# A change to a kernel

A Trainium2 kernel in raw Bass for eight cores. Each change is traced through the code before it is run; then its result is given, and at the end why.

## The inputs

From the reference program:

~~~python
kernel_name = 'mk_recurrent_d1_jaxref_2048_8c30a0'
def setup_inputs(seed: int = 0):
    np.random.seed(seed)
    _w = jnp.asarray
    def _L0_attn_setup():
        import jax, jax.numpy as jnp
        import numpy as np
        B, S, H, D = (2, 4096, 16, 128)
        HID = H * D
        C = 128
        EPS = 1e-06
        key = jax.random.key(seed)
        ks = jax.random.split(key, 9)
        sc = 0.02
        w = lambda k: jax.random.normal(k, (HID, HID), jnp.float32) * sc
        return {'x': jax.random.normal(ks[0], (B, S, HID), jnp.float32), 'Wq': w(ks[1]), 'bq': jnp.zeros((HID,), jnp.float32), 'Wk': w(ks[2]), 'bk': jnp.zeros((HID,), jnp.float32), 'Wv': w(ks[3]), 'bv': jnp.zeros((HID,), jnp.float32), 'Wo': w(ks[4]), 'bo': jnp.zeros((HID,), jnp.float32)}
    _L0_attn_in = _L0_attn_setup()
    def _L0_ffn_setup():
        import jax, jax.numpy as jnp
        import numpy as np
        EPS = 1e-05
        key = jax.random.key(seed)
        k1, k2 = jax.random.split(key)
        B, S, D_IN, D_OUT = (8, 2048, 2048, 2048)
        x = jax.random.normal(k1, (B, S, D_IN), dtype=jnp.float32)
        W = jax.random.normal(k2, (D_IN, D_OUT), dtype=jnp.float32)
        ln_w = jnp.ones((D_IN,), dtype=jnp.float32)
        ln_b = jnp.zeros((D_IN,), dtype=jnp.float32)
        return {'x': x, 'W': W, 'ln_w': ln_w, 'ln_b': ln_b}
    _L0_ffn_in = _L0_ffn_setup()
    _d = {
        "L0_attn_x": _L0_attn_in["x"],
        "L0_attn_Wq": _L0_attn_in["Wq"],
        "L0_attn_bq": _L0_attn_in["bq"],
        "L0_attn_Wk": _L0_attn_in["Wk"],
        "L0_attn_bk": _L0_attn_in["bk"],
        "L0_attn_Wv": _L0_attn_in["Wv"],
        "L0_attn_bv": _L0_attn_in["bv"],
        "L0_attn_Wo": _L0_attn_in["Wo"],
        "L0_attn_bo": _L0_attn_in["bo"],
        "L0_ffn_W": _L0_ffn_in["W"],
        "L0_ffn_ln_w": _L0_ffn_in["ln_w"],
        "L0_ffn_ln_b": _L0_ffn_in["ln_b"],
    }
    _x0 = _d["L0_attn_x"]
    _d["L0_attn_x"] = jax.random.normal(jax.random.fold_in(jax.random.key(seed), 1), (8, 4096, 2048), dtype=_x0.dtype)
    del _x0
    return _d
~~~

## The kernel

This version passes the check below. Parts that the changes do not touch are left out, as marked.

~~~python
import numpy as np
import ml_dtypes
from contextlib import ExitStack
import concourse.bass as bass
import concourse.mybir as mybir
from concourse.bass_utils import run_bass_kernel_spmd
F32 = mybir.dt.float32
BF16 = mybir.dt.bfloat16
AF = mybir.ActivationFunctionType
ALU = mybir.AluOpType
AX = mybir.AxisListType.X
S = 4096
D = 2048
H = 16
T = 1024
NP = S // T
NT = D // 128
MT = T // 128
EPS_LN = 1e-5
EPS_AT = 1e-6
N_CORES = 8
NG = 160
QK0 = 32
# ... lines 24 to 37 stand in the diff
        turn.append(("g", g))
# ... lines 39 to 46 stand in the diff
TURN = turn_of_banks()
PLACE = {what: k for k, what in enumerate(TURN)}
def unit(p, h, s):
    return (p * H + h) * 2 + s
def slot_units(t):
    hh, r = divmod(t, 4)
# ... lines 53 to 61 left out
def build_nc():
    nc = bass.Bass("TRN2", target_bir_lowering=False, dynamic_dma_scratch_size=8192)
    x_in = nc.dram_tensor("x", [S, D], F32, kind="ExternalInput")
# ... lines 65 to 74 left out
    lnb_in = nc.dram_tensor("lnb", [128, NT], F32, kind="ExternalInput")
    identb_in = nc.dram_tensor("identb", [128, 128], BF16, kind="ExternalInput")
    maskb_in = nc.dram_tensor("maskb", [128, 128], BF16, kind="ExternalInput")
    wscf = nc.dram_tensor("wscf", [4, 128, 8192], BF16, kind="Internal")
    with ExitStack() as ctx:
        e_ = ctx.enter_context
        def sb(name, shape, dt, cx=None):
            return (cx or ctx).enter_context(nc.sbuf_tensor(name, shape, dt))
        ring = [sb(f"ring{i}", [128, 8192], BF16) for i in range(3)]
        state = sb("state", [128, D], F32)
        c_b = sb("c_b", [128, D], F32)
        sg = [sb(f"sg{i}", [128, 512], BF16) for i in range(8)]
        brow = [sb(f"brow{i}", [128, 512], F32) for i in range(2)]
        xy = [sb(f"xy{i}", [128, 512], F32) for i in range(4)]
        identb = sb("identb_s", [128, 128], BF16)
        maskb = sb("maskb_s", [128, 128], BF16)
        ones_b = sb("ones_b", [128, 128], BF16)
        ones_f = sb("ones_f", [128, 128], F32)
        bq = sb("bq", [128, NT], F32)
# ... lines 94 to 101 stand in the diff
        lst = [sb(f"lst{i}", [128, 4], F32) for i in range(2)]
        r2 = sb("r2", [128, 2 * MT], F32)
        eps_ln = sb("eps_ln", [128, 1], F32)
# ... lines 105 to 111 left out
        with ExitStack() as cx:
            tf = [sb(f"tf{i}", [128, 512], F32, cx) for i in range(2)]
            to = [sb(f"to{i}", [128, 512], F32, cx) for i in range(2)]
            with ExitStack() as cy:
                qh = [sb(f"qh{i}", [128, T], BF16, cy) for i in range(2)]
                kh = [sb(f"kh{i}", [128, T], BF16, cy) for i in range(2)]
# ... lines 118 to 124 left out
            with ExitStack() as cy:
                xln = [sb(f"xln{i}", [128, D], F32, cy) for i in range(2)]
                xn = [sb(f"xn{i}", [128, D], BF16, cy) for i in range(2)]
                big = [sb(f"big{i}", [128, NT * T], BF16, cy) for i in range(2)]
                with ExitStack() as cz:
                    stg = [sb(f"stg{i}", [128, D], F32, cz) for i in range(2)]
                    tern = [sb(f"tern{i}", [128, D], BF16, cz) for i in range(4)]
# ... lines 132 to 148 stand in the diff
        s_br = [sem(f"br{i}") for i in range(2)]
        s_stg = [sem(f"stg{i}") for i in range(2)]
# ... lines 151 to 157 stand in the diff
        s_kv = sem("kv")
        s_z = sem("z")
        s_out = sem("out")
        s_aseq = sem("aseq")
        s_evq = sem("evq")
# ... lines 163 to 175 stand in the diff
        s_vev = sem("vev")
        s_fev = sem("fev")
        s_oev = sem("oev")
        s_yd = sem("yd")
# ... lines 180 to 186 left out
        s_nrm = sem("nrm")
        s_bn = sem("bn")
        s_xn = sem("xn")
# ... lines 190 to 196 stand in the diff
            return big[(2 * p + 1) % 3]
        def blocks(ap):
            return ap.rearrange("p (j c) -> p j c", c=128)
# ... lines 200 to 213 stand in the diff
                        "p (i t) -> p i t", t=T)[:, :, m * 128:(m + 1) * 128],
                    in_=xn[g % 2][:, :]).then_inc(s_xt[g % 2], 16)
            def load_bias(p, e):
                k = p * 8 + e
                if 2 <= e < 6:
                    sync.wait_ge(s_vev, p * 32 + (e - 1) * 8)
                elif e >= 6:
                    sync.wait_ge(s_oev, p * 32 + (e - 5) * 8)
                elif p > 0:
                    sync.wait_ge(s_oev, (p - 1) * 32 + (e + 3) * 8)
                src = (bv_in, bo_in)[e // 4]
                n = e % 4
                sync.dma_start(
                    out=brow[k % 2][:, :],
                    in_=src[0:1, n * 512:(n + 1) * 512].broadcast_to([128, 512])
                    ).then_inc(s_br[k % 2], 16)
            def load_piece(a, second):
                n, q = divmod(a, 4)
                k = a + 16 * second
                if second:
                    if a < 2:
                        sync.wait_ge(s_abs, 15 + a)
                    else:
# ... lines 237 to 242 stand in the diff
            def store_piece(b):
                n, q = divmod(b, 4)
                sync.wait_ge(s_wp, b + 1)
                sync.dma_start(out=wscf[n, :, q * D:(q + 1) * D],
                               in_=wpr[b % 2][:, 0:D]).then_inc(s_wst[b % 2], 16)
            def load_xr(p, n, m):
# ... lines 249 to 315 stand in the diff
                p, ci = divmod(c, NCHUNK)
                sl = c % 3
                if c >= 3:
                    gpsimd.wait_ge(s_mm, 8 * (c - 2))
                if ci < 4:
                    src = wv_in[ci, :, :]
                elif ci < 12:
                    src = wqk_in[ci - 4, :, :]
                elif ci % 2 == 0:
                    n = (ci - 12) // 2
                    src = wscf[n, :, :]
                    if p == 0:
                        gpsimd.wait_ge(s_wst[0], 16 * (2 * n + 2))
                        gpsimd.wait_ge(s_wst[1], 16 * (2 * n + 2))
                else:
                    src = wo_in[(ci - 12) // 2, :, :]
# ... lines 332 to 335 left out
            def store_y(k):
                pn, m = divmod(k, 8)
                p, n = divmod(pn, 4)
                g = p * MT + m
                gpsimd.wait_ge(s_yd, k + 1)
# ... lines 341 to 357 stand in the diff
        @block.scalar
        def _(scalar):
            chain = 0
            def chained(i):
                nonlocal chain
                chain += 1
                i.then_inc(s_aseq, 1)
                scalar.wait_ge(s_aseq, chain)
            def ln_rs(g):
                i = g % 2
                p, m = divmod(g, MT)
                r2c = (p % 2) * MT + m
                scalar.wait_ge(s_bn, g + 1)
                chained(scalar.activation(lst[i][:, 0:1], mv[i][:, 1:2], AF.Ln,
                                          bias=eps_ln[:, :]))
                scalar.activation(lst[i][:, 1:2], lst[i][:, 0:1], AF.Exp, scale=-0.5)
                chained(scalar.activation(lst[i][:, 2:3], lst[i][:, 0:1], AF.Exp,
                                          scale=-1.0))
                chained(scalar.activation(lst[i][:, 3:4], mv[i][:, 1:2], AF.Ln,
                                          bias=eps_ln[:, :], scale=lst[i][:, 2:3]))
                scalar.activation(r2[:, r2c:r2c + 1], lst[i][:, 3:4], AF.Exp,
                                  scale=-0.5).then_inc(s_r, 1)
            def evict_qk(p, t):
                h, r = divmod(t, 4)
                j = p * 64 + t
                b = (bq, bk)[r // 2]
                scalar.wait_ge(s_mm, p * NG + QK0 + t + 1)
                bank = pj[PLACE["g", p * NG + QK0 + t] % 4]
                if j >= 2:
                    scalar.wait_ge(s_kq, j - 1)
                if p > 0 and t < 2:
                    scalar.wait_ge(s_yd, p * 32)
                scalar.activation(ee[j % 2][:, :], bank[:, :], AF.Exp,
                                  bias=b[:, h:h + 1])
                scalar.activation(er[j % 2][:, :], bank[:, :], AF.Relu,
                                  bias=b[:, h:h + 1]).then_inc(s_evq, 1)
            def recip_z(u):
                scalar.wait_ge(s_z, u + 1)
                if u > 0:
                    scalar.wait_ge(s_nrm, u)
# ... lines 398 to 402 left out
            def state_first(u, h):
                if u % 2 == 1:
                    scalar.wait_ge(s_st, u)
                elif u >= 32:
# ... lines 407 to 409 left out
                scalar.copy(kvb[u % 2][:, 0:128], state[:, h * 128:(h + 1) * 128]
                            ).then_inc(s_s0, 1)
            def state_rest(u):
                scalar.wait_ge(s_ch, u + 1)
                scalar.copy(kvb[u % 2][:, 128:512], ch[:, :]).then_inc(s_s13, 1)
            def attention(p, t):
                z, a, kv = slot_units(t)
                if z:
                    recip_z(unit(p, *z))
                if a:
# ... lines 420 to 425 stand in the diff
                                  accum_out=wstat[:, a:a + 1]).then_inc(s_abs, 1)
            def weigh_piece(b):
                q = b % 4
                scalar.wait_ge(s_ter, b + 1)
                for i in range(4):
                    k = q * 4 + i
                    last = scalar.activation(
                        wpr[b % 2][:, i * 512:(i + 1) * 512],
# ... lines 434 to 485 stand in the diff
            def chained(i):
                nonlocal chain
                chain += 1
                i.then_inc(s_vseq, 1)
# ... lines 490 to 507 stand in the diff
                k = p * 8 + n
                vector.wait_ge(s_mm, p * NG + n * 8 + m + 1)
                if m == 0:
                    vector.wait_ge(s_br[k % 2], 16 * (k // 2 + 1))
                c0 = m * D + n * 512
                vector.tensor_tensor(vbuf(p)[:, c0:c0 + 512],
                                     pj[PLACE["g", p * NG + n * 8 + m] % 4][:, :],
                                     brow[k % 2][:, :], ALU.add).then_inc(s_vev, 1)
            def finish_qk(p, t):
                h, r = divmod(t, 4)
# ... lines 518 to 526 left out
                vector.scalar_tensor_tensor(
                    dst[:, s * 512:(s + 1) * 512], ee[j % 2][:, :], 1.0,
                    er[j % 2][:, :], ALU.min, ALU.add).then_inc(s_kq, 1)
# ... lines 530 to 535 left out
            def mask(u):
# ... lines 537 to 539 left out
                vector.tensor_tensor(
                    blocks(am[u % 2][:, :]), blocks(pa[:, :]),
                    maskb[:, :].unsqueeze(1).broadcast_to([128, 4, 128]),
                    ALU.mult).then_inc(s_am, 1)
            def sum_k(u, p, h, s):
# ... lines 545 to 548 left out
                vector.tensor_tensor_scan(cum[:, :], k, k, kc[:, h:h + 1],
                                          ALU.add, ALU.bypass).then_inc(s_scan, 1)
# ... lines 551 to 558 left out
            def states(u, h):
# ... lines 560 to 568 left out
                vector.tensor_tensor(ch[:, 256:384], ch[:, 128:256], kv[:, 256:384],
                                     ALU.add).then_inc(s_ch, 1)
# ... lines 571 to 574 left out
            def normalise(u, p, h, s):
                vector.wait_ge(s_out, u + 1)
                vector.wait_ge(s_rz, u + 1)
                vector.tensor_tensor(
                    bass.AP(vbuf(p), s * 4 * D + h * 128,
                            [[NT * T, 128], [D, 4], [1, 128]]),
                    blocks(po[:, :]), blocks(rz[:, :]), ALU.mult).then_inc(s_nrm, 1)
            def attention(p, t):
                z, a, kv = slot_units(t)
                if a:
                    u = unit(p, *a)
                    k_tokens(u)
                    mask(u)
                    sum_k(u, p, *a)
                if z:
                    normalise(unit(p, *z), p, *z)
                if kv:
                    u = unit(p, *kv)
                    states(u, kv[0])
                    q_sum_k(u, *kv)
# ... lines 595 to 597 left out
            def threshold_out():
                tot = pj[PLACE["scale", 0] % 4]
                vector.wait_ge(s_scl, 1)
                vector.tensor_scalar(thr[:, 0:1], tot[:, 0:1], 0.5 / (D * D), None,
                                     ALU.mult)
                vector.tensor_scalar(thr[:, 1:2], tot[:, 0:1], -0.5 / (D * D), None,
                                     ALU.mult).then_inc(s_thr, 1)
            def ternary(b):
                n, q = divmod(b, 4)
                k = 16 + b
# ... lines 608 to 614 stand in the diff
                vector.scalar_tensor_tensor(
                    tern[q][:, :], stg[k % 2][:, :], thr[:, 0:1], tern[q][:, :],
                    ALU.is_gt, ALU.subtract).then_inc(s_ter, 1)
            def evict_f(p, n, m):
                j = (p * 4 + n) * 8 + m
                i = FO0 + n * 16 + m
                vector.wait_ge(s_mm, p * NG + i + 1)
                if j >= 2:
                    vector.wait_ge(s_silu, j - 1)
                if p == 0 and m == 0:
                    vector.wait_ge(s_cb, n + 1)
                r2c = (p % 2) * MT + m
                vector.scalar_tensor_tensor(
                    tf[j % 2][:, :], pj[PLACE["g", p * NG + i] % 4][:, :], r2[:, r2c:r2c + 1],
                    c_b[:, n * 512:(n + 1) * 512], ALU.mult, ALU.add
                    ).then_inc(s_fev, 1)
            def evict_o(p, n, m):
# ... lines 632 to 634 left out
                vector.wait_ge(s_mm, p * NG + i + 1)
                if m == 0:
                    vector.wait_ge(s_br[k % 2], 16 * (k // 2 + 1))
                if j >= 2:
                    vector.wait_ge(s_yd, j - 1)
                vector.tensor_tensor(to[j % 2][:, :],
                                     pj[PLACE["g", p * NG + i] % 4][:, :],
                                     brow[k % 2][:, :], ALU.add).then_inc(s_oev, 1)
                vector.wait_ge(s_oev, j + 1)
                vector.wait_ge(s_silu, j + 1)
                chained(vector.tensor_tensor(to[j % 2][:, :], to[j % 2][:, :],
                                             sg[m][:, :], ALU.mult))
                vector.wait_ge(s_xr[j % 4], 16 * (j // 4 + 1))
                vector.tensor_tensor(xy[j % 4][:, :], to[j % 2][:, :], xy[j % 4][:, :],
                                     ALU.add).then_inc(s_yd, 1)
            vector.memset(eps_ln[:, :], EPS_LN)
            vector.memset(eps_at[:, :], EPS_AT)
            vector.memset(ones_b[:, :], 1.0)
# ... lines 653 to 684 stand in the diff
                        if t == SCALE_SLOT:
# ... lines 686 to 704 stand in the diff
                k = PLACE[what]
                if k >= 4:
# ... lines 707 to 714 stand in the diff
                        p, i = divmod(n, NG)
                        if i < QK0:
                            tensor.wait_ge(s_vev, p * 32 + i + 1)
                        elif i < FO0:
                            tensor.wait_ge(s_evq, p * 64 + i - QK0 + 1)
                        elif (i - FO0) % 16 < 8:
                            tensor.wait_ge(
                                s_fev, p * 32 + (i - FO0) // 16 * 8 + i % 8 + 1)
                        else:
                            tensor.wait_ge(
                                s_oev, p * 32 + (i - FO0) // 16 * 8 + i % 8 + 1)
                return pj[k % 4]
            def wait_chunk(c, j):
                tensor.wait_ge(s_w[c % 3][j], 16 * (c // 3 + 1))
            def rows(p, i, c, src, m):
                bank = take_bank(("g", p * NG + i))
                for k in range(NT):
                    if i % 8 == 0 and k % 4 == 0:
                        wait_chunk(c, k // 4)
                    last = tensor.matmul(
                        bank[:, :], src(k, m), ring[c % 3][:, k * 512:(k + 1) * 512],
                        start=(k == 0), stop=(k == NT - 1))
                last.then_inc(s_mm, 1)
            def columns(p, h, r, c):
                bank = take_bank(("g", p * NG + QK0 + h * 4 + r))
# ... lines 740 to 742 left out
                for k in range(NT):
                    if h % 2 == 0 and r % 2 == 0 and k % 8 == 0:
                        wait_chunk(c, r + k // 8)
                    last = tensor.matmul(
# ... lines 747 to 750 left out
                last.then_inc(s_mm, 1)
            def scores(u, p, h, s):
# ... lines 753 to 756 left out
                for j in range(4):
                    c0 = s * 512 + j * 128
                    last = tensor.transpose(pxt[u % 2][:, j * 128:(j + 1) * 128],
                                            k[:, c0:c0 + 128], identb[:, :])
                last.then_inc(s_kt, 1)
                if u > 0:
                    tensor.wait_ge(s_am, u)
                for j in range(4):
                    c0 = s * 512 + j * 128
                    last = tensor.matmul(pa[:, j * 128:(j + 1) * 128],
                                         k[:, c0:c0 + 128], q[:, c0:c0 + 128],
                                         start=True, stop=True)
                last.then_inc(s_a, 1)
            def outer(u, p, h, s):
                tensor.wait_ge(s_kft, u + 1)
                for j in range(4):
                    v0 = (s * 4 + j) * D + h * 128
                    last = tensor.matmul(px[u % 2][:, j * 128:(j + 1) * 128],
# ... lines 775 to 777 left out
                last.then_inc(s_kv, 1)
            def outputs(u, p, h, s):
# ... lines 780 to 787 left out
                if u > 0:
                    tensor.wait_ge(s_nrm, u)
                for j in range(4):
                    c0 = s * 512 + j * 128
                    v0 = (s * 4 + j) * D + h * 128
                    tensor.matmul(po[:, j * 128:(j + 1) * 128],
                                  kvb[u % 2][:, j * 128:(j + 1) * 128],
                                  q[:, c0:c0 + 128], start=True, stop=False)
                    last = tensor.matmul(po[:, j * 128:(j + 1) * 128],
# ... lines 797 to 799 left out
                last.then_inc(s_out, 1)
            def attention(p, t):
                z, a, kv = slot_units(t)
                if z:
                    outputs(unit(p, *z), p, *z)
                if a:
                    scores(unit(p, *a), p, *a)
                if kv:
                    outer(unit(p, *kv), p, *kv)
            def ternary(t):
                if t == SCALE_SLOT:
                    bank = take_bank(("scale", 0))
# ... lines 812 to 835 stand in the diff
                    return xbuf(p)[:, c0:c0 + 128]
# ... lines 837 to 866 stand in the diff
    if "nc" not in _NC_CACHE:
        _NC_CACHE["nc"] = build_nc()
    return _NC_CACHE["nc"]
def kernel(L0_attn_x, L0_attn_Wq, L0_attn_bq, L0_attn_Wk, L0_attn_bk,
# ... lines 871 to 874 left out
    def colmajor16(v):
        return np.ascontiguousarray(
            np.asarray(v, dtype=np.float32).reshape(NT, 128).T)
    def tiles(w, width):
        w = np.asarray(w, dtype=np.float32).reshape(NT, 128, D // width, width)
        return np.ascontiguousarray(w.transpose(2, 1, 0, 3)).reshape(
            D // width, 128, NT * width)
# ... lines 882 to 906 left out
~~~

## The check

Each version is built for the chip and then run in the instruction-level simulator with its race detector on. The run must end, and the outputs must be finite and agree with the reference within bounds. A version can fail by a data race, a semaphore race, a deadlock, NaN or inf, wrong values, a read of memory that it has not written, or a refusal by the build. The simulator fills memory that was never written with NaN and refuses most reads of bytes that still belong to an earlier tile. The race detector takes semaphore waits and drains, with what follows from them, as order. Queue order serves between TensorE's matmuls and transposes, except in the row-tile case below; on another engine it does not order a compute instruction's write after an earlier compute instruction's read, whatever the distance. It also counts as data races, when nothing orders them, two engines on one PSUM bank and 32-partition quadrant, reads included; two matmuls from different row tiles of one tiling mode into one bank and quadrant; and two Pool instructions in which different Q7 cores both read or both write the same 16 partitions, the cores being counted from each operand's start partition. A wait on an engine's compute instruction covers its earlier compute instructions. Most reads of SBUF or PSUM bytes last written under another tensor's name are refused, padding included.

## Change 1, to the kernel above

~~~diff
--- before.py
+++ after.py
@@ -24,14 +24,23 @@
 FO0 = 96
 NCHUNK = 20
 LAST_SLOT = 68
-SCALE_SLOT = 15
+SCALE_SLOT = 20
 def tern_slot(b):
-    return 17 + (11 * b) // 4
-def c_slot(n):
-    return tern_slot(4 * n + 3) + 2
+    return 22 + (19 * b) // 4
 TERN_AT = {tern_slot(b): b for b in range(16)}
-C_AT = {c_slot(n): n for n in range(4)}
-B_AT = {c_slot(n) + 1: n for n in range(4)}
+B_AT = {tern_slot(4 * n + 3) + 3: n for n in range(4)}
+def abs_step(a):
+    return 17 + 2 * a if a < 7 else QK0 + 2 * (a - 7) + 1
+ABS_AT = {abs_step(a): a for a in range(16)}
+def ln_step(p, m):
+    if p == 0:
+        return FO0 + 16 * (2 + m // 4) + 2 + 4 * (m % 4)
+    return FO0 + 16 * (m // 2) + 8 + 4 * (m % 2)
+LN_AT = [{ln_step(p, m): (p + 1) * MT + m for m in range(MT)} if p + 1 < NP else {}
+         for p in range(NP)]
+def of_fo(i):
+    n, m = divmod(i - FO0, 16)
+    return n, m % 8, m >= 8
 def turn_of_banks():
     turn = []
     for g in range(NP * NG):
@@ -39,8 +48,6 @@
         t = g - QK0
         if t == SCALE_SLOT:
             turn.append(("scale", 0))
-        if t in C_AT:
-            turn.append(("c", C_AT[t]))
         if t in B_AT:
             turn.append(("b", B_AT[t]))
     return turn
@@ -94,8 +101,6 @@
         bk = sb("bk", [128, NT], F32)
         lnw = sb("lnw_s", [128, NT], F32)
         lnb = sb("lnb_s", [128, NT], F32)
-        lnb3 = sb("lnb3", [128, 3 * NT], BF16)
-        lnr = sb("lnr", [128, 2 * NT], F32)
         kc = sb("kc", [128, H], F32)
         bst = [sb(f"bst{i}", [128, 24], F32) for i in range(2)]
         mv = [sb(f"mv{i}", [128, 2], F32) for i in range(2)]
@@ -132,17 +137,19 @@
                 with ExitStack() as cz:
                     wpr = [sb(f"wpr{i}", [128, 2 * D], BF16, cz) for i in range(2)]
                 big.append(sb("big2", [128, NT * T], BF16, cy))
-        c3 = xy[0]
+                xfirst = xln + stg
         pj = [e_(nc.psum_tensor(f"pj{i}", [128, 512], F32)) for i in range(4)]
         px = [e_(nc.psum_tensor(f"px{i}", [128, 512], F32)) for i in range(2)]
-        pxt = [t.ap().bitcast(BF16) for t in px]
         pa = e_(nc.psum_tensor("pa", [128, 512], F32))
         po = e_(nc.psum_tensor("po", [128, 512], F32))
+        pxt = [t.ap().bitcast(BF16) for t in px]
+        ptr = pxt + [t.ap().bitcast(BF16) for t in (pa, po)]
         def sem(name):
             return e_(nc.semaphore(name))
+        s_id = sem("id")
         s_ini = sem("ini")
         s_w = [[sem(f"w{i}_{j}") for j in range(4)] for i in range(3)]
-        s_x = [sem(f"x{i}") for i in range(2)]
+        s_x = [sem(f"x{i}") for i in range(4)]
         s_xt = [sem(f"xt{i}") for i in range(2)]
         s_xr = [sem(f"xr{i}") for i in range(4)]
         s_ys = [sem(f"ys{i}") for i in range(4)]
@@ -151,7 +158,7 @@
         s_wst = [sem(f"wst{i}") for i in range(2)]
         s_mm = sem("mm")
         s_scl = sem("scl")
-        s_cmm = sem("cmm")
+        s_tr = sem("tr")
         s_bmm = sem("bmm")
         s_kt = sem("kt")
         s_a = sem("a")
@@ -163,13 +170,15 @@
         s_silu = sem("silu")
         s_abs = sem("abs")
         s_wp = sem("wp")
-        s_c3 = sem("c3")
+        s_xc = sem("xc")
         s_cb = sem("cb")
         s_lnz = sem("lnz")
         s_rz = sem("rz")
         s_s0 = sem("s0")
         s_s13 = sem("s13")
         s_r = sem("r")
+        s_pseq = sem("pseq")
+        s_acc = sem("acc")
         s_vseq = sem("vseq")
         s_vini = sem("vini")
         s_kq = sem("kq")
@@ -190,7 +199,7 @@
         s_ter = sem("ter")
         s_wsum = sem("wsum")
         s_thr = sem("thr")
-        INI_ALL = 6 * 16
+        INI_ALL = 5 * 16
         def xbuf(p):
             return big[(2 * p) % 3]
         def vbuf(p):
@@ -200,14 +209,27 @@
         block = e_(nc.Block())
         @block.sync
         def _(sync):
+            def load_first(m):
+                if m >= 4:
+                    sync.wait_ge(s_xn, m - 3)
+                sync.dma_start(out=xfirst[m % 4][:, :],
+                               in_=x_in[m * 128:(m + 1) * 128, :]
+                               ).then_inc(s_x[m % 4], 16)
             def load_x(g):
-                if g >= 2:
-                    sync.wait_ge(s_xn, g - 1)
+                if g == MT:
+                    sync.wait_ge(s_wst[0], 8 * 16)
+                    sync.wait_ge(s_wst[1], 8 * 16)
+                    sync.wait_ge(s_acc, 16)
+                if g % MT == 0:
+                    sync.wait_ge(s_nrm, g // MT * 32)
+                sync.wait_ge(s_xn, g - 1)
                 sync.dma_start(out=xln[g % 2][:, :],
                                in_=x_in[g * 128:(g + 1) * 128, :]
                                ).then_inc(s_x[g % 2], 16)
             def transpose_x(g):
                 p, m = divmod(g, MT)
+                if m == 0 and p > 1:
+                    sync.wait_ge(s_mm, (p - 1) * NG)
                 sync.wait_ge(s_xn, g + 1)
                 sync.dma_start_transpose(
                     out=xbuf(p)[:, :].rearrange(
@@ -237,6 +259,8 @@
                         sync.wait_ge(s_wst[a % 2], 16 * (a // 2))
                 elif a >= 2:
                     sync.wait_ge(s_abs, a - 1)
+                else:
+                    sync.wait_ge(s_xn, MT)
                 sync.dma_start(out=stg[k % 2][:, :],
                                in_=wf_in[n, :, q * D:(q + 1) * D]
                                ).then_inc(s_stg[k % 2], 16)
@@ -249,67 +273,55 @@
                 k = (p * 4 + n) * 8 + m
                 if k >= 4:
                     sync.wait_ge(s_ys[k % 4], 16 * (k // 4))
-                elif k == 0:
-                    sync.wait_ge(s_cb, 4)
                 g = p * MT + m
                 sync.dma_start(out=xy[k % 4][:, :],
                                in_=x_in[g * 128:(g + 1) * 128, n * 512:(n + 1) * 512]
                                ).then_inc(s_xr[k % 4], 16)
-            load_x(0)
-            load_x(1)
-            load_bias(0, 0)
-            load_bias(0, 1)
-            for m in range(MT):
-                transpose_x(m)
-                if m + 2 < MT:
-                    load_x(m + 2)
-            for p in range(NP):
-                if p == 0:
-                    for a in range(4):
-                        load_piece(a, 0)
-                load_bias(p, 2)
-                if p == 0:
-                    for a in range(4, 8):
-                        load_piece(a, 0)
-                load_bias(p, 3)
-                if p == 0:
-                    for a in range(8, 16):
-                        load_piece(a, 0)
-                load_bias(p, 4)
-                load_bias(p, 5)
-                if p == 0:
+            def ternary(i):
+                t = i - QK0
+                if i in ABS_AT and ABS_AT[i] >= 2:
+                    load_piece(ABS_AT[i], 0)
+                if i == 15:
+                    sync.wait_ge(s_mm, 14)
+                    load_piece(0, 0)
+                    load_piece(1, 0)
+                if t == SCALE_SLOT - 1:
                     load_piece(0, 1)
                     load_piece(1, 1)
-                    for b in range(16):
-                        store_piece(b)
-                        if b + 2 < 16:
-                            load_piece(b + 2, 1)
-                for n in range(4):
-                    for m in range(4):
+                if t - 1 in TERN_AT:
+                    store_piece(TERN_AT[t - 1])
+                if t - 2 in TERN_AT and TERN_AT[t - 2] + 2 < 16:
+                    load_piece(TERN_AT[t - 2] + 2, 1)
+            load_first(0)
+            load_first(1)
+            load_bias(0, 0)
+            load_first(2)
+            load_first(3)
+            load_bias(0, 1)
+            for m in range(4, MT):
+                load_first(m)
+            for p in range(NP):
+                for i in range(NG):
+                    if p == 0:
+                        ternary(i)
+                    if i in (8, 16, 24, 32):
+                        load_bias(p, i // 8 + 1)
+                    if i < FO0:
+                        continue
+                    n, m, o = of_fo(i)
+                    if not o and m < 4:
                         load_xr(p, n, m)
-                    g = (p + 1) * MT + 2 * n
-                    if p + 1 < NP:
-                        if n == 0:
-                            sync.wait_ge(s_nrm, (p + 1) * 32)
-                        if n == 0 and p == 0:
-                            sync.wait_ge(s_wst[0], 8 * 16)
-                            sync.wait_ge(s_wst[1], 8 * 16)
-                            sync.wait_ge(s_cmm, 4)
-                        load_x(g)
-                        load_x(g + 1)
-                    load_xr(p, n, 4)
-                    if p + 1 < NP:
-                        if n == 0 and p > 0:
-                            sync.wait_ge(s_mm, p * NG)
-                        transpose_x(g)
-                    for m in range(5, 8):
-                        load_xr(p, n, m)
-                    if p + 1 < NP:
-                        transpose_x(g + 1)
-                    if n < 2:
-                        load_bias(p, 6 + n)
-                    elif p + 1 < NP:
-                        load_bias(p + 1, n - 2)
+                    if o and 2 <= m < 6:
+                        load_xr(p, n, m + 2)
+                    if i + 5 in LN_AT[p]:
+                        load_x(LN_AT[p][i + 5])
+                    if i - 2 in LN_AT[p]:
+                        transpose_x(LN_AT[p][i - 2])
+                    if o and m == 7:
+                        if n < 2:
+                            load_bias(p, 6 + n)
+                        elif p + 1 < NP:
+                            load_bias(p + 1, n - 2)
         @block.gpsimd
         def _(gpsimd):
             def load_chunk(c):
@@ -341,17 +353,46 @@
                 gpsimd.dma_start(
                     out=y_out[g * 128:(g + 1) * 128, n * 512:(n + 1) * 512],
                     in_=xy[k % 4][:, :]).then_inc(s_ys[k % 4], 16)
-            for c in range(NP * NCHUNK + 2):
-                if c < NP * NCHUNK:
-                    load_chunk(c)
-                p, ci = divmod(c - 2, NCHUNK)
-                if c >= 3 and (ci - 1) % 2 == 1 and ci - 1 >= 13:
-                    store_y((p * 4 + (ci - 14) // 2) * 8 + 7)
-                if c >= 3 and ci == 0 and p > 0:
-                    store_y((p * 4 - 1) * 8 + 7)
-                if c >= 2 and ci >= 13 and ci % 2 == 1:
-                    for m in range(7):
-                        store_y((p * 4 + (ci - 13) // 2) * 8 + m)
+            chain = 0
+            def chained(i):
+                nonlocal chain
+                chain += 1
+                i.then_inc(s_pseq, 1)
+                gpsimd.wait_ge(s_pseq, chain)
+            def constants(b):
+                n, q = divmod(b, 4)
+                acc = c_b[:, n * 512:(n + 1) * 512]
+                gpsimd.wait_ge(s_ter, b + 1)
+                for i in range(4):
+                    k = q * 4 + i
+                    piece = tern[q][:, i * 512:(i + 1) * 512]
+                    if k == 0:
+                        op = gpsimd.tensor_scalar(acc, piece, lnb[:, 0:1], None, ALU.mult)
+                    else:
+                        op = gpsimd.scalar_tensor_tensor(
+                            acc, piece, lnb[:, k:k + 1], acc, ALU.mult, ALU.add)
+                    if i < 3:
+                        chained(op)
+                op.then_inc(s_acc, 1)
+                gpsimd.wait_ge(s_acc, b + 1)
+            load_chunk(0)
+            gpsimd.wait_ge(s_xn, 3)
+            load_chunk(1)
+            gpsimd.wait_ge(s_mm, 6)
+            load_chunk(2)
+            gpsimd.wait_ge(s_ini, INI_ALL)
+            for p in range(NP):
+                for i in range(NG):
+                    if p == 0 and i - 1 - QK0 in TERN_AT:
+                        constants(TERN_AT[i - 1 - QK0])
+                    c = p * NCHUNK + (i + 1) // 8 + 2
+                    if i % 8 == 7 and c < NP * NCHUNK:
+                        load_chunk(c)
+                    k = p * NG + i - 1
+                    if k > FO0 and (k % NG == NG - 1 or i - 1 >= FO0):
+                        n, m, o = of_fo(k % NG)
+                        if o:
+                            store_y((k // NG * 4 + n) * 8 + m)
             store_y(NP * 32 - 1)
             for i in range(4):
                 gpsimd.wait_ge(s_ys[i], 16 * (NP * 32 // 4))
@@ -420,6 +461,13 @@
                     state_first(unit(p, *a), a[0])
                 if kv:
                     state_rest(unit(p, *kv))
+            def silu(p, n, m):
+                j = (p * 4 + n) * 8 + m
+                scalar.wait_ge(s_fev, j + 1)
+                if j >= 8:
+                    scalar.wait_ge(s_yd, j - 7)
+                scalar.activation(sg[m][:, :], tf[j % 2][:, :], AF.Silu
+                                  ).then_inc(s_silu, 1)
             def abs_piece(a):
                 scalar.wait_ge(s_stg[a % 2], 16 * (a // 2 + 1))
                 scalar.activation(stg[a % 2][:, :], stg[a % 2][:, :], AF.Abs,
@@ -434,52 +482,54 @@
                         tern[q][:, i * 512:(i + 1) * 512], AF.Copy,
                         scale=lnw[:, k:k + 1])
                 last.then_inc(s_wp, 1)
-            def ternary(t):
+            def ternary(i):
+                t = i - QK0
+                if i in ABS_AT:
+                    abs_piece(ABS_AT[i])
                 if t - 1 in TERN_AT:
                     weigh_piece(TERN_AT[t - 1])
-                if t in C_AT:
-                    n = C_AT[t]
-                    scalar.wait_ge(s_cmm, n + 1)
-                    if n > 0:
-                        scalar.wait_ge(s_bmm, n)
-                    scalar.copy(c3[0:3, :], pj[PLACE["c", n] % 4][0:3, :]
-                                ).then_inc(s_c3, 1)
                 if t in B_AT:
                     n = B_AT[t]
                     scalar.wait_ge(s_bmm, n + 1)
                     scalar.copy(c_b[:, n * 512:(n + 1) * 512],
                                 pj[PLACE["b", n] % 4][:, :]).then_inc(s_cb, 1)
-            scalar.dma_start(out=identb[:, :], in_=identb_in[:, :]).then_inc(s_ini, 16)
+            def copy_x(m):
+                for half in range(2):
+                    scalar.wait_ge(s_tr, 2 * m + half + 1)
+                    last = scalar.copy(
+                        xbuf(0)[:, :].rearrange("p (i t) -> p i t", t=T)[
+                            :, half * 8:half * 8 + 8, m * 128:(m + 1) * 128],
+                        blocks(ptr[(2 * m + half) % 4][:, :]))
+                last.then_inc(s_xc, 1)
+            scalar.dma_start(out=identb[:, :], in_=identb_in[:, :]).then_inc(s_id, 16)
             scalar.dma_start(out=maskb[:, :], in_=maskb_in[:, :]).then_inc(s_ini, 16)
             scalar.dma_start(out=bq[:, :], in_=bq_in[:, :]).then_inc(s_ini, 16)
             scalar.dma_start(out=bk[:, :], in_=bk_in[:, :]).then_inc(s_ini, 16)
             scalar.dma_start(out=lnw[:, :], in_=lnw_in[:, :]).then_inc(s_ini, 16)
             scalar.dma_start(out=lnb[:, :], in_=lnb_in[:, :]).then_inc(s_ini, 16)
             scalar.wait_ge(s_vini, 1)
+            ln_rs(0)
+            ln_rs(1)
             for m in range(MT):
-                ln_rs(m)
+                copy_x(m)
+                if m + 2 < MT:
+                    ln_rs(m + 2)
             scalar.wait_ge(s_ini, INI_ALL)
-            for a in range(16):
-                abs_piece(a)
             for p in range(NP):
-                for t in range(64):
-                    evict_qk(p, t)
-                    attention(p, t)
+                for i in range(NG):
+                    t = i - QK0
+                    if QK0 <= i < FO0:
+                        evict_qk(p, t)
+                    if 0 <= t <= LAST_SLOT:
+                        attention(p, t)
+                    if i >= FO0:
+                        n, m, o = of_fo(i)
+                        if not o:
+                            silu(p, n, m)
                     if p == 0:
-                        ternary(t)
-                for n in range(4):
-                    for m in range(MT):
-                        j = (p * 4 + n) * 8 + m
-                        if n == 0 and 64 + m <= LAST_SLOT:
-                            attention(p, 64 + m)
-                        scalar.wait_ge(s_fev, j + 1)
-                        if j >= 8:
-                            scalar.wait_ge(s_yd, j - 7)
-                        scalar.activation(sg[m][:, :], tf[j % 2][:, :], AF.Silu
-                                          ).then_inc(s_silu, 1)
-                    if p + 1 < NP:
-                        ln_rs((p + 1) * MT + 2 * n)
-                        ln_rs((p + 1) * MT + 2 * n + 1)
+                        ternary(i)
+                    if i in LN_AT[p]:
+                        ln_rs(LN_AT[p][i])
         @block.vector
         def _(vector):
             chain = 0
@@ -490,18 +540,26 @@
                 vector.wait_ge(s_vseq, chain)
             def ln_stats(g):
                 i = g % 2
-                vector.wait_ge(s_x[i], 16 * (g // 2 + 1))
+                if g < MT:
+                    xs = xfirst[g % 4]
+                    vector.wait_ge(s_x[g % 4], 16 * (g // 4 + 1))
+                else:
+                    xs = xln[i]
+                    vector.wait_ge(s_x[i], 16 * (2 + (g - MT) // 2 + 1))
                 for j in range(4):
                     last = vector.bn_stats(bst[i][:, j * 6:(j + 1) * 6],
-                                           xln[i][:, j * 512:(j + 1) * 512])
+                                           xs[:, j * 512:(j + 1) * 512])
                 chained(last)
                 vector.bn_aggr(mv[i][:, :], bst[i][:, :]).then_inc(s_bn, 1)
             def ln_apply(g):
                 i = g % 2
+                xs = xfirst[g % 4] if g < MT else xln[i]
                 vector.wait_ge(s_r, g + 1)
-                if g >= 2:
-                    vector.wait_ge(s_xt[i], 16 * (g // 2))
-                vector.tensor_scalar(xn[i][:, :], xln[i][:, :], mv[i][:, 0:1],
+                if 2 <= g < MT + 2:
+                    vector.wait_ge(s_tr, 2 * (g - 1))
+                elif g >= MT + 2:
+                    vector.wait_ge(s_xt[i], 16 * ((g - MT) // 2))
+                vector.tensor_scalar(xn[i][:, :], xs[:, :], mv[i][:, 0:1],
                                      lst[i][:, 1:2], ALU.subtract, ALU.mult
                                      ).then_inc(s_xn, 1)
             def evict_v(p, n, m):
@@ -608,7 +666,7 @@
                 vector.wait_ge(s_stg[k % 2], 16 * (k // 2 + 1))
                 vector.wait_ge(s_thr, 1)
                 if n > 0:
-                    vector.wait_ge(s_cmm, n)
+                    vector.wait_ge(s_acc, b - 3)
                     vector.wait_ge(s_wp, b - 3)
                 chained(vector.tensor_scalar(tern[q][:, :], stg[k % 2][:, :],
                                              thr[:, 1:2], None, ALU.is_lt))
@@ -653,32 +711,29 @@
             vector.memset(ones_f[:, :], 1.0)
             vector.memset(kc[:, :], 0.0)
             vector.memset(state[:, :], 0.0).then_inc(s_vini, 1)
-            vector.wait_ge(s_vini, 1)
             ln_stats(0)
+            ln_stats(1)
             ln_apply(0)
             vector.wait_ge(s_ini, INI_ALL)
-            split = lnb3[:, :].rearrange("p (i c) -> p i c", c=3)
-            rest = [lnr[:, 0:NT], lnr[:, NT:2 * NT]]
-            chained(vector.tensor_copy(split[:, :, 0], lnb[:, :]))
-            chained(vector.tensor_tensor(rest[0], lnb[:, :], split[:, :, 0],
-                                         ALU.subtract))
-            chained(vector.tensor_copy(split[:, :, 1], rest[0]))
-            chained(vector.tensor_tensor(rest[1], rest[0], split[:, :, 1],
-                                         ALU.subtract))
-            vector.tensor_copy(split[:, :, 2], rest[1]).then_inc(s_vini, 1)
-            ln_stats(1)
-            ln_apply(1)
             for p in range(NP):
-                for n in range(4):
-                    for m in range(MT):
-                        if p == 0 and n == 0 and m + 2 < MT:
-                            ln_stats(m + 2)
-                        evict_v(p, n, m)
-                        if p == 0 and n == 0 and m + 2 < MT:
-                            ln_apply(m + 2)
-                for t in range(64):
-                    attention(p, t)
-                    finish_qk(p, t)
+                for i in range(NG):
+                    t = i - QK0
+                    if p == 0 and i + 2 < MT:
+                        ln_stats(i + 2)
+                    if p == 0 and i + 1 < MT:
+                        ln_apply(i + 1)
+                    if i < QK0:
+                        evict_v(p, i // 8, i % 8)
+                    if 0 <= t <= LAST_SLOT:
+                        attention(p, t)
+                    if QK0 <= i < FO0:
+                        finish_qk(p, t)
+                    if i >= FO0:
+                        n, m, o = of_fo(i)
+                        if o:
+                            evict_o(p, n, m)
+                        else:
+                            evict_f(p, n, m)
                     if p == 0:
                         if t == SCALE_SLOT - 1:
                             threshold()
@@ -686,19 +741,10 @@
                             threshold_out()
                         if t in TERN_AT:
                             ternary(TERN_AT[t])
-                for n in range(4):
-                    for m in range(MT):
-                        if n == 0 and 64 + m <= LAST_SLOT:
-                            attention(p, 64 + m)
-                        evict_f(p, n, m)
-                    g = (p + 1) * MT + 2 * n
-                    for m in range(MT):
-                        evict_o(p, n, m)
-                        if p + 1 < NP:
-                            if m == 0 or m == 4:
-                                ln_stats(g + m // 4)
-                            if m == 1 or m == 5:
-                                ln_apply(g + m // 4)
+                    if i in LN_AT[p]:
+                        ln_stats(LN_AT[p][i])
+                    if i - 1 in LN_AT[p]:
+                        ln_apply(LN_AT[p][i - 1])
         @block.tensor
         def _(tensor):
             def take_bank(what):
@@ -707,8 +753,6 @@
                     kind, n = TURN[k - 4]
                     if kind == "scale":
                         tensor.wait_ge(s_thr, 1)
-                    elif kind == "c":
-                        tensor.wait_ge(s_c3, n + 1)
                     elif kind == "b":
                         tensor.wait_ge(s_cb, n + 1)
                     else:
@@ -812,24 +856,28 @@
                     tensor.wait_ge(s_wsum, 1)
                     tensor.matmul(bank[:, 0:1], ones_f[:, :], wsum[:, :],
                                   start=True, stop=True).then_inc(s_scl, 1)
-                if t in C_AT:
-                    n = C_AT[t]
-                    bank = take_bank(("c", n))
-                    tensor.wait_ge(s_ter, 4 * n + 4)
-                    for k in range(NT):
-                        c0 = (k % 4) * 512
-                        last = tensor.matmul(bank[0:3, :], lnb3[:, k * 3:(k + 1) * 3],
-                                             tern[k // 4][:, c0:c0 + 512],
-                                             start=(k == 0), stop=(k == NT - 1))
-                    last.then_inc(s_cmm, 1)
                 if t in B_AT:
                     n = B_AT[t]
                     bank = take_bank(("b", n))
-                    tensor.wait_ge(s_c3, n + 1)
-                    tensor.matmul(bank[:, :], ones_f[0:3, :], c3[0:3, :],
+                    tensor.wait_ge(s_acc, 4 * n + 4)
+                    tensor.matmul(bank[:, :], ones_f[:, :],
+                                  c_b[:, n * 512:(n + 1) * 512],
                                   start=True, stop=True).then_inc(s_bmm, 1)
-            tensor.wait_ge(s_ini, INI_ALL)
-            tensor.wait_ge(s_vini, 2)
+            def transpose_x(m):
+                tensor.wait_ge(s_xn, m + 1)
+                if m >= 2:
+                    tensor.wait_ge(s_xc, m - 1)
+                for half in range(2):
+                    bank = ptr[(2 * m + half) % 4]
+                    for k in range(8):
+                        c0 = (half * 8 + k) * 128
+                        last = tensor.transpose(bank[:, k * 128:(k + 1) * 128],
+                                                xn[m % 2][:, c0:c0 + 128],
+                                                identb[:, :])
+                    last.then_inc(s_tr, 1)
+            tensor.wait_ge(s_vini, 1)
+            tensor.wait_ge(s_id, 16)
+            transpose_x(0)
             for p in range(NP):
                 def xtile(k, m):
                     c0 = k * T + m * 128
@@ -837,30 +885,33 @@
                 def otile(k, m):
                     c0 = m * D + k * 128
                     return vbuf(p)[:, c0:c0 + 128]
-                c0 = p * NCHUNK
-                for n in range(4):
-                    for m in range(MT):
-                        if n == 0:
-                            g = p * MT + m
+                for i in range(NG):
+                    t = i - QK0
+                    c = p * NCHUNK + i // 8
+                    if i < MT:
+                        if p == 0:
+                            if i + 1 < MT:
+                                transpose_x(i + 1)
+                            tensor.wait_ge(s_xc, i + 1)
+                        else:
+                            g = (p - 1) * MT + i
                             tensor.wait_ge(s_xt[g % 2], 16 * (g // 2 + 1))
-                        rows(p, n * 8 + m, c0 + n, xtile, m)
-                for t in range(64):
-                    h, r = divmod(t, 4)
-                    columns(p, h, r, c0 + 4 + h // 2)
-                    if t == 4:
+                    if i == QK0 + 4:
                         tensor.wait_ge(s_vev, (p + 1) * 32)
-                    attention(p, t)
+                    if i == FO0 + 8:
+                        tensor.wait_ge(s_nrm, (p + 1) * 32)
+                    if i < QK0:
+                        rows(p, i, c, xtile, i % 8)
+                    elif i < FO0:
+                        columns(p, t // 4, t % 4, c)
+                    elif of_fo(i)[2]:
+                        rows(p, i, c, otile, i % 8)
+                    else:
+                        rows(p, i, c, xtile, i % 8)
+                    if 0 <= t <= LAST_SLOT:
+                        attention(p, t)
                     if p == 0:
                         ternary(t)
-                for n in range(4):
-                    for m in range(MT):
-                        rows(p, FO0 + n * 16 + m, c0 + 12 + 2 * n, xtile, m)
-                        if n == 0 and 64 + m <= LAST_SLOT:
-                            attention(p, 64 + m)
-                    if n == 0:
-                        tensor.wait_ge(s_nrm, (p + 1) * 32)
-                    for m in range(MT):
-                        rows(p, FO0 + n * 16 + 8 + m, c0 + 13 + 2 * n, otile, m)
     return nc
 _NC_CACHE = {}
 def _get_nc():
~~~

### Trace

1. Hunks in order.
- Slot tables: `SCALE_SLOT` is 20, `tern_slot(b)` is `22 + (19*b)//4`, `B_AT` changes, and `ABS_AT`, `ln_step`, `LN_AT` and `of_fo` are new. The "c" entries leave the bank turn.
- SBUF: `lnb3`, `lnr` and `c3` go, and `xfirst = xln + stg` is new.
- PSUM: `ptr` is four bf16 views, over px0, px1, pa and po.
- Semaphores: `s_id`, `s_tr`, `s_xc`, `s_pseq` and `s_acc` are new, `s_x` grows to four, `s_cmm` and `s_c3` go, and `INI_ALL` is 80.
- Sync: `load_first`, a changed `load_x`, and one loop over i in 0..159 per pass.
- Pool: `constants(b)` accumulates in `c_b`, and stores and chunk loads follow i.
- Scalar: `silu`, `copy_x`, and `abs_piece` spread over steps.
- Vector: `ln_stats` and `ln_apply` read `xfirst` for g < 8, and evictions follow i.
- PE: the first pass's x tiles are transposed on PE, and the "b" matmul reads `c_b`.

2. Initial loads. `identb` increments `s_id`. maskb, bq, bk, lnw and lnb make 5 × 16 = 80 on `s_ini`. PE waits for `s_id` 16 before its first transpose, and Pool waits for `INI_ALL` before it reads lnb. These counts agree.

3. First x tiles. `load_first(4)` waits for `s_xn` 1 and reuses xln0, and `load_first(7)` waits for `s_xn` 4 and reuses stg1. `s_x[0..3]` get two loads each, so 32. `ln_stats(5)` waits for `s_x[1]` 32. Later g=8 waits for `16*(2+0+1)` = 48 on `s_x[0]`, its third load. Pieces 0 and 1 enter stg after `wait_ge(s_xn, MT)`, once all eight tiles have been read. That holds.

4. Is a vector write after an earlier read of mv or bst left unordered? Order: stats(0), stats(1), apply(0), stats(2), apply(1). `bn_aggr` of tile 2 writes mv0 after `chained(last)`, and that wait covers apply(0). bst0 is rewritten in stats(2), after the chained wait in stats(1), which covers aggr(0). lst0 is rewritten by `ln_rs(2)` after `s_bn` 3, which also follows that chain. Each pair has its wait.

5. PE transposes. Tile m uses ptr[(2m)%4] and ptr[(2m+1)%4]. Tile 2 reuses px0 and px1 after `wait_ge(s_xc, 1)`. Eight 128-column bf16 blocks fill 2 KiB, one bank. `ln_apply(2)` waits for `s_tr` 2, tile 0 on PE, and g=9 waits for `s_tr` 16. `rows` for tile i waits for `s_xc` i+1. The last wait, `s_xc` 8, precedes any attention use of pa or po.

6. Pool accumulation. Each of the four operations in a piece is chained or followed by `wait_ge(s_acc, b + 1)`. For n > 0 `ternary(b)` waits for `s_acc` b-3 and `s_wp` b-3 before it rewrites tern[q]. PE reads `c_b` after `s_acc` 4n+4, and scalar overwrites it after `s_bmm`. All operands are SBUF. Ordered.

7. Aliasing. wpr is opened after the stg/tern stack has closed, and big2 after wpr, so big2 shares these bytes. `load_x(8)` therefore carries waits that every store of wpr is complete:
`if g == MT: sync.wait_ge(s_wst[0], 8 * 16)`, then `sync.wait_ge(s_wst[1], 8 * 16)`, then `s_acc` 16.
Each of the 16 stores adds 16 on `s_wst[b % 2]`, so 128 on each semaphore needs b=14 and b=15 stored. Both are issued by sync, the same in-order stream. Where does each sit in the loop?

8. Store steps. `ternary(i)` on sync stores when `t - 1 in TERN_AT`, with t = i - 32.
- b=0: slot 22, t=23, i=55.
- b=7: slot 22+33=55, t=56, i=88.
- b=14: slot 22 + 266//4 = 22+66 = 88, t=89, i=121.
- b=15: slot 22 + 285//4 = 22+71 = 93, t=94, i=126.

9. Load step. `ln_step(0, 0)` is 96 + 16*2 + 2 + 0 = 130. `if i + 5 in LN_AT[p]: load_x(...)` gives `load_x(8)` at i=125. There sync has issued b=0..14, so `s_wst[0]` can reach 128, while `s_wst[1]` has only b=1,3,5,7,9,11,13, seven stores, 112. `wait_ge(s_wst[1], 128)` waits for an increment that only `store_piece(15)` at i=126 gives, later on the same sync stream. Can another place supply it? `store_piece` is the printed incrementer, and its printed calls are in the sync loop only. At i=125 `ternary(125)` runs before `load_x`, but t-1 is 92, not a key. So sync blocks on itself.

10. Does the rest then stop too? Sync never issues the `load_xr` calls after i=125. At i=125 `of_fo(125)` gives n=1, m=5, o true, and `load_xr(0,1,7)` has just been issued, before the `load_x` test. The xr for n=2 is due at i=128, and `evict_o` of n=2 waits for `s_xr`. Vector stops there, or at `ln_stats(8)`, which waits for `s_x[0]` 48. i=130 runs `ln_stats(8)`, whose load never starts. The kernel cannot end.

11. Remaining places. A second gap is in the transposes. `ln_step(0, 7)` = 96+48+2+12 = 158, and `if i - 2 in LN_AT[p]` would need i=160, past `range(NG)`. So `transpose_x(15)` is never issued. In pass 1 at i=7 PE waits for `s_xt[1]` 64, with only g=9, 11 and 13 giving 48. The next odd one, g=17, needs `load_x(16)` first, behind `s_nrm` 64, which PE must pass i=7 to produce. That is a second hang, later.

12. The other passes. The keys there are 104 to 156, so the transposes at key+2 end at 158, inside the range. `load_x(16)` at i=99 waits for `s_nrm` 64, made by slot 68 at i=100 on the other engines. xr 0..3 are already issued then, so no cycle forms. `transpose_x` with m=0, p>1 waits for `s_mm` (p-1)*160, which protects the older vbuf. `c_b` is ready: the last `B_AT` is 96, i=128, before `evict_f` of n=3 at 144.

13. Weighing. Accesses up to i=125 showed their waits in the printed lines, and no race or illegal operand was found there. The sync self-wait at i=125 holds on every schedule and comes first. The missing transpose would hang pass 1 even without it. The forecast is a hang in pass 0, with sync stuck on `s_wst[1]` at 112 of 128.

Verdict before the run: it deadlocks (chance of passing: 3 in 100).

### Result

The version was refused by the build.

~~~text
ValueError: I-621: Engine Pool is invalid for TensorScalarPtr instruction. Must be DVE. A scalar_tensor_tensor runs only on the Vector engine (DVE), and the compiler refuses the program. Use nc.vector.scalar_tensor_tensor
  line 919, in _get_nc: _NC_CACHE["nc"] = build_nc()
  line 325, in build_nc: @block.gpsimd
  line 387, in _: constants(TERN_AT[i - 1 - QK0])
  line 372, in constants: op = gpsimd.scalar_tensor_tensor(
~~~

## Trying a fix

The build stops at `constants`: `gpsimd.scalar_tensor_tensor` becomes a TensorScalarPtr on Pool, and the build admits that form only on DVE. The change's new `else` branch asks for it at k=1. The `gpsimd.tensor_scalar` for k=0 was built before it without a refusal. Pool therefore needs a product and a separate add, with room for the product. Columns 1024 to 1535 of `stg[b % 2]` serve: `ternary(b)` has finished with them, `wpr` fills only the lower half, and `load_piece(b + 2, 1)` can wait for `s_acc`. A new tensor could exceed SBUF. The refusal hides two hangs named in steps 9 and 11. `load_x(8)` stands at i=125, before `store_piece(15)` at i=126, and `transpose_x(15)` falls at i=160, outside the loop. Loads four steps ahead and transposes one step behind mend both.

~~~diff
--- before.py
+++ after.py
@@ -258,4 +258,5 @@
                     else:
                         sync.wait_ge(s_wst[a % 2], 16 * (a // 2))
+                        sync.wait_ge(s_acc, a - 1)
                 elif a >= 2:
                     sync.wait_ge(s_abs, a - 1)
@@ -314,8 +315,8 @@
                     if o and 2 <= m < 6:
                         load_xr(p, n, m + 2)
-                    if i + 5 in LN_AT[p]:
-                        load_x(LN_AT[p][i + 5])
-                    if i - 2 in LN_AT[p]:
-                        transpose_x(LN_AT[p][i - 2])
+                    if i + 4 in LN_AT[p]:
+                        load_x(LN_AT[p][i + 4])
+                    if i - 1 in LN_AT[p]:
+                        transpose_x(LN_AT[p][i - 1])
                     if o and m == 7:
                         if n < 2:
@@ -363,4 +364,5 @@
                 n, q = divmod(b, 4)
                 acc = c_b[:, n * 512:(n + 1) * 512]
+                part = stg[b % 2][:, 1024:1536]
                 gpsimd.wait_ge(s_ter, b + 1)
                 for i in range(4):
@@ -370,6 +372,7 @@
                         op = gpsimd.tensor_scalar(acc, piece, lnb[:, 0:1], None, ALU.mult)
                     else:
-                        op = gpsimd.scalar_tensor_tensor(
-                            acc, piece, lnb[:, k:k + 1], acc, ALU.mult, ALU.add)
+                        chained(gpsimd.tensor_scalar(part, piece, lnb[:, k:k + 1],
+                                                     None, ALU.mult))
+                        op = gpsimd.tensor_tensor(acc, acc, part, ALU.add)
                     if i < 3:
                         chained(op)
~~~

Product and add are separate Pool instructions, each followed by a wait. Piece b+2 cannot enter `stg` before `s_acc` b+1. At i=126 `store_piece(15)` is issued before `load_x(8)`, and `transpose_x(15)` comes at i=159, when vector applies tile 15. No SBUF is added. What remains is the placement of `wpr` over `stg`, a later refusal of the pointer product on Pool, and an alias or wait in lines left out. A pass is more likely than not. Chance of passing: 69 in 100.

The patched version passed the check.

The run confirms that the product and the add build on Pool and that the patched order ends with right values; it was not run on a chip. The patch cures the fault for the check and keeps the accumulation on Pool. It gives up one step of `load_x`'s lead and makes reloads of `stg` wait for Pool. Neither the added wait nor the two moves of the x tiles was tested alone.

## Why change 1 failed

The deciding rule comes from the message: a `scalar_tensor_tensor` runs only on the Vector engine. Before the change, every printed call of it was a `vector.` call, and the constants came from a TensorE matmul over `lnb3`.

A second rule decides the hidden hangs: an engine that waits for an increment which only its own later instructions bring about waits for ever, and a transpose placed past the end of its loop is never issued.

On a chip. The build refuses this version, so no program exists and nothing reaches a chip.

The trace in hindsight. Step 6 missed the refusal. Its order holds, but it closed the Pool accumulation with "All operands are SBUF. Ordered." It tested memory and waits, and assumed that Pool may issue `scalar_tensor_tensor`. The printed code held a cue: every other printed `scalar_tensor_tensor` is a `vector.` call, and this one is new on `gpsimd`. The ban itself had to be known as a rule of the build.

The hang of steps 8 to 10 recounts correctly, and so does step 11's lost transpose. Neither was run, because the build stops earlier. The patched version moves both places and passes, which agrees with the count but does not test either hang alone.

Step 13 and the verdict are false as a forecast of this version's result: they name a hang in pass 0, but no program was built that could hang. Step 13 found no "illegal operand" but did not ask about illegal instructions.

To carry over. When a change moves arithmetic to Pool, check each new opcode against the engines allowed to issue it before tracing waits. A build refusal precedes any hang, and `scalar_tensor_tensor` is refused on Pool even though the `tensor_scalar` and `tensor_tensor` calls of the patch build there.
